# A change to a kernel

A Trainium2 kernel in raw Bass. Each change is traced through the code before it is run; then its result is given, and at the end why.

## The inputs

From the reference program:

~~~python
kernel_name = 'mk_conv_seq_d2_conv_nchw512_r2_0c22c0'
~~~

The reference program's inputs, by name, type and shape:

~~~text
x: float32 [4, 256, 32, 32]
L0_conv_Wb: float32 [256, 256]
L0_conv_Wc: float32 [256, 256]
L0_conv_Wd: float32 [256, 256]
L0_conv_gamma: float32 [1]
L1_conv_gamma: float32 [256]
L1_conv_beta: float32 [256]
L1_conv_wq: float32 [256, 256]
L1_conv_bq: float32 [256]
L1_conv_wk: float32 [256, 256]
L1_conv_bk: float32 [256]
L1_conv_wv: float32 [256, 256]
L1_conv_bv: float32 [256]
L1_conv_wp: float32 [256, 256]
L1_conv_bp: float32 [256]
~~~

## The kernel

This version passes the check below. Parts that the changes do not touch are left out, as marked.

~~~python
from contextlib import ExitStack
import concourse.bass as bass
from concourse import mybir
F32 = mybir.dt.float32
F32R = mybir.dt.float32r
ALU = mybir.AluOpType
ACT = mybir.ActivationFunctionType
AX_X = mybir.AxisListType.X
P = 128
IMAGES = 4
C = 256
KT = C // P
N = 1024
H = 512
NT = N // P
HEADS = 4
HD = C // HEADS
PAIRS = HEADS // 2
GROUP = C // 32
EPS = 1e-5
QSCALE = HD ** -0.5
T0_IMAGE = NT
T1_IMAGE = HEADS * NT
T1_BASE = IMAGES * T0_IMAGE
LAG = 2
FIRST_A = ["a0", "a1", "a2", "a3"]
D_STEPS = [1, 2, 4, 5]
# ... lines 28 to 33 left out
def ends(parts):
    return [g if isinstance(g, str) else g[0] for g in parts if isinstance(g, str) or g[1] == g[2] - 1]
D_GROUPS = ["d0", "d1", "d2", "d3"]
# ... lines 37 to 46 left out
GN_STEP = 13
AV_PARTS = 4
# ... lines 49 to 54 left out
PAIR_ENDS = ["prev_av7", "av1", "av3", "av5"]
WARM_UP = (10, 8)
SUM_BEHIND, PAIR_BEHIND = 1, 2
DVE_TILES = 1
EPILOGUE_AV, EPILOGUE_OUT = ["left_av", "right_av"], ["left_out", "right_out"]
SIDE = H // 2
NORM_STEPS0 = [3, 4, 5, 6]
NORM_STEPS1 = [5, 9, 13, 17]
X_HALVES = 2
def of_image(parts, first=False, last=False):
    def has(name):
        return not ((first and name.startswith("prev_")) or (last and name.startswith("next_"))
                    or (not first and name.startswith("first_")))
    return [g for g in parts if has(g if isinstance(g, str) else g[0])]
STRETCHES = {"first_a": (FIRST_A, 1), "layer0": (PARTS0, IMAGES - 1), "layer0_last": (PARTS0_LAST, 1),
# ... lines 70 to 89 left out
PLACES, BASES = place_groups()
class Plan:
    def __init__(self, stretch, repeat=0):
        self.names = ends(STRETCHES[stretch][0])
        self.places = PLACES[stretch]
        self.base = BASES[stretch] + len(self.names) * repeat
        self.first, self.last = stretch == "layer1_first", stretch == "layer1_last"
    def has(self, name):
        return name in self.names
    def number(self, name):
        return self.base + self.names.index(name)
    def bank(self, name):
        return self.places[name][0]
    def before(self, name):
        return self.base + self.places[name][1]
    def until(self, name, kinds):
        return sum(n.removeprefix("prev_").removeprefix("next_").removeprefix("first_").startswith(kinds)
                   for n in self.names[:self.names.index(name) + 1])
def plan0(i, last=False):
    return Plan("layer0_last") if last else Plan("layer0", i)
def plan1(i):
    if isinstance(i, int) and i == 0:
        return Plan("layer1_first")
    if isinstance(i, int) and i == IMAGES - 1:
        return Plan("layer1_last")
    return Plan("layer1", i - 1)
EXP_CREDIT = 2
TRANS_CREDIT = 4
SPLIT_CREDIT = 2
GROUP_CREDIT = 6
EVAC_CREDIT = 2
FREE_CREDIT = 1
BQ, BK, BV, BP, GNW, GNB, GAMMA = 0, 2, 4, 6, 8, 10, 12
NVEC = 13
GN_SETS = [(0, IMAGES - 1), (IMAGES - 1, IMAGES)]
WEIGHTS = ["b", "c", "d", "q", "k", "v", "p"]
LATER_WEIGHTS = WEIGHTS[2:]
def products(his, los):
    (ah, bh), (al, bl) = his, los
    return [(ah, bh), (al, bh), (ah, bl)]
def build(nc, x, weights, vecs, out):
    y_dram = nc.dram_tensor("y_scratch", (IMAGES, KT, P, N), F32, kind="Internal").ap()
    ctx = ExitStack()
    with ctx:
        def sb(name, shape, dt=F32, scope=ctx):
            return scope.enter_context(nc.sbuf_tensor(name, shape, dt))
        def sem(name):
            return ctx.enter_context(nc.semaphore(name))
        vec = sb("vec", [P, NVEC])
# ... lines 139 to 154 left out
        w_hi = {w: sb(f"w{w}_hi", [P, KT, C], F32R) for w in "dqkvp"}
        w_lo = {w: sb(f"w{w}_lo", [P, KT, C], F32R) for w in "dqkvp"}
        start = ExitStack()
        w_raw = {w: sb(f"w{w}_raw", [P, KT, C], F32, start) for w in "bc"}
        w_later = sb("w_later", [P, len(LATER_WEIGHTS), KT, C], F32, start)
        w_raw.update({w: w_later[:, n, :, :] for n, w in enumerate(LATER_WEIGHTS)})
        bc_hi = {w: sb(f"w{w}_hi", [P, KT, C], F32R, start) for w in "bc"}
        bc_lo = {w: sb(f"w{w}_lo", [P, KT, C], F32R, start) for w in "bc"}
# ... lines 163 to 179 left out
        sb("unused", [P, 3 * N], F32, layer0)
        d_hi = sb("d_hi", [P, NT, C], F32R, layer0)
        d_lo = sb("d_lo", [P, NT, C], F32R, layer0)
        y_out = sb("y_out", [P, 4, H], F32, layer0)
        layer0.close()
        q_st = sb("q_st", [P, HEADS, N], F32R)
        k_st = sb("k_st", [P, 2, HEADS, N], F32R)
        qk = sb("qk", [P, 2, 2, H], F32R)
        v_st = sb("v_st", [P, NT, HEADS, 2, HD], F32R)
        o_sum = sb("o_sum", [P, 2, H])
        o_hi = sb("o_hi", [P, KT, H], F32R)
        o_lo = sb("o_lo", [P, KT, H], F32R)
        y_res = sb("y_res", [P, 2, H])
        scores = ctx.enter_context(nc.psum_tensor("scores", [P, 2, N], F32))
        trans = ctx.enter_context(nc.psum_tensor("trans", [P, 2, H], F32))
        acc = ctx.enter_context(nc.psum_tensor("acc", [P, 2, H], F32))
        consts_ready = sem("consts_ready")
        vec_loaded = sem("vec_loaded")
        w_loaded = sem("w_loaded")
        later_loaded = sem("later_loaded")
        w_high = sem("w_high")
        w_split = sem("w_split")
        x_loaded = [sem("x_loaded0"), sem("x_loaded1")]
        x_high = sem("x_high")
        x_split = sem("x_split")
        res_loaded = sem("res_loaded")
        y_ready = sem("y_ready")
        y_stored = sem("y_stored")
        scores_ready = sem("scores_ready")
        max_ready = sem("max_ready")
        exp_ready = sem("exp_ready")
        rsum_ready = sem("rsum_ready")
        prob_ready = sem("prob_ready")
        last_prob_ready = sem("last_prob_ready")
        transposed = sem("transposed")
        pt_high = sem("pt_high")
        pt_split = sem("pt_split")
        acc_done = sem("acc_done")
        acc_high = sem("acc_high")
        acc_evac = sem("acc_evac")
        gn_chain = sem("gn_chain")
        gn_var_ready = sem("gn_var_ready")
        gn_root_ready = sem("gn_root_ready")
# ... lines 223 to 236 left out
        out_stored = sem("out_stored")
        pool_steps = sem("pool_steps")
        plan_first_a, plan_epilogue = Plan("first_a"), Plan("epilogue")
        CHUNK_DMA = 4 * 16
        QK_IMAGE = 4 * CHUNK_DMA
        def head_outputs(step):
            return [name for name in ends(step) if "av" in name]
        def other_groups(step):
            return [name for name in ends(step) if "av" not in name]
        def h_difference(engine, c):
            k, half = c // 2, c % 2
            cols = slice(half * H, (half + 1) * H)
            engine.tensor_tensor(h_lo[:, k, cols], y_in[:, k, half, :], h_hi[:, k, cols].bitcast(F32),
                                 ALU.subtract).then_inc(h_split, 1)
        def pair_difference(engine, pair):
            engine.tensor_tensor(o_lo[:, pair, :], o_sum[:, pair, :], o_hi[:, pair, :].bitcast(F32),
                                 ALU.subtract).then_inc(o_split, 1)
        def flat(ap):
            return ap.rearrange("p a b -> p (a b)")
        def pt_block(buf, half_slot, t, h):
            return buf[:, half_slot, 4 * h:4 * h + 4, (t % 4) * P:(t % 4 + 1) * P]
        def d_part(buf, n):
            return buf[:, 2 * n:2 * n + 2, :].rearrange("p a b -> p (a b)")
        def qk_bias(r):
            return vec[:, BK + r // 4:BK + r // 4 + 1] if r % 4 >= 2 else bq8[:, r // 4:r // 4 + 1]
        block = ctx.enter_context(nc.Block())
        @block.sync
        def _(sp):
            for s in (y_stored, out_stored, *qk_stacked):
                sp.sem_inc(s, FREE_CREDIT)
            for w in "bc":
                sp.dma_start(w_raw[w][:, :, :], weights[w].rearrange("(k p) c -> p k c", p=P)).then_inc(w_loaded, 16)
            def load_x(i):
                for half in range(X_HALVES):
                    cols = slice(half * H, (half + 1) * H)
                    sp.dma_start(x_raw[:, :, cols], x[i, :, :, cols].rearrange("k p n -> p k n")).then_inc(x_loaded[half], 16)
            load_x(0)
            sp.dma_start(vec[:, :], vecs).then_inc(vec_loaded, 16)
            sp.dma_start(w_later[:, :, :, :].rearrange("p w k c -> p (w k) c"),
                         weights["later"].rearrange("w p c -> p w c")).then_inc(later_loaded, 16)
            def evacuated(plan, name):
                sp.wait_ge(acc_evac, EVAC_CREDIT + plan.number(name) + 1)
            def restack(plan, name):
                r = int(name[-1])
# ... lines 281 to 283 left out
                for n in range(2):
                    head, rows = 2 * pair + n, slice(n * HD, (n + 1) * HD)
                    for u in range(2):
                        if is_k:
                            dst, src = k_st[u * HD:(u + 1) * HD, :, head, cols], qk[rows, slot, :, :]
                        else:
                            dst, src = q_st[u * HD:(u + 1) * HD, head, cols], qk[rows, slot, u, :]
                        sp.dma_start(dst.bitcast(F32), src.bitcast(F32)).then_inc(qk_stacked[slot], 16)
            def load_y(i):
                sp.dma_start(y_in[:, :, :, :], y_dram[i].rearrange("k p (a n) -> p k a n", a=2)).then_inc(y_loaded, 16)
            def image0(i, last):
                plan = plan0(i, last)
                sp.wait_ge(y_stored, FREE_CREDIT + i * 64)
                for a in range(4):
                    sp.dma_start(y_out[:, a, :], x[i, a % 2, :, (a // 2) * H:(a // 2 + 1) * H]).then_inc(res_loaded, 16)
                if last:
                    load_y(0)
                else:
                    sp.wait_ge(x_split, X_HALVES * (i + 1))
                    load_x(i + 1)
                for name in plan.names:
                    if name.startswith("next_qk"):
                        restack(plan, name)
                    elif name.startswith("av"):
                        a = int(name[-1])
                        sp.wait_ge(y_ready, 4 * i + a + 1)
                        sp.dma_start(y_dram[i, a % 2, :, (a // 2) * H:(a // 2 + 1) * H], y_out[:, a, :])\
                            .then_inc(y_stored, 16)
# ... lines 312 to 314 left out
            def load_residual(i, half):
                sp.wait_ge(out_stored, FREE_CREDIT + 64 * i + 32 * half)
                for o in range(2):
                    sp.dma_start(y_res[:, o, :], y_dram[i, o, :, half * H:(half + 1) * H]).then_inc(yres_loaded, 16)
            def store(plan, name, i):
                n = int(name[-1])
                evacuated(plan, name)
                sp.dma_start(out[i, n % 2, :, (n // 2) * H:(n // 2 + 1) * H], y_res[:, n % 2, :]).then_inc(out_stored, 16)
            def image1(i):
                plan = plan1(i)
                if plan.first:
                    restack(plan, "first_qk6")
                    sp.wait_ge(y_stored, FREE_CREDIT + IMAGES * 64)
                restack(plan, "qk7")
                if not plan.last:
                    sp.wait_ge(h_split, 4 * i + 4)
                    load_y(i + 1)
                if not plan.first:
                    store(plan, "prev_out2", i - 1)
                    store(plan, "prev_out3", i - 1)
                load_residual(i, 0)
                for name in plan.names:
                    if name.startswith("next_qk"):
                        restack(plan, name)
                    elif name.startswith("out"):
                        store(plan, name, i)
                load_residual(i, 1)
            image1(0)
            with sp.Fori(1, IMAGES - 1) as i:
                image1(i)
            image1(IMAGES - 1)
            for side, name in enumerate(EPILOGUE_OUT):
                cols = slice(side * SIDE, (side + 1) * SIDE)
                evacuated(plan_epilogue, name)
                sp.dma_start(out[IMAGES - 1, :, :, H:2 * H][:, :, cols].rearrange("k p n -> p k n"),
                             y_res[:, :, cols]).then_inc(out_stored, 16)
            sp.wait_ge(out_stored, FREE_CREDIT + IMAGES * 64)
        @block.gpsimd
        def _(pool):
            pool.sem_inc(o_split, FREE_CREDIT)
            nc.gpsimd.memset(ident[:, :], 0.0).then_inc(consts_ready, 1)
            nc.gpsimd.memset(gavg[:, :], 1.0 / GROUP).then_inc(consts_ready, 1)
            pool.wait_ge(consts_ready, 2)
            nc.gpsimd.affine_select(out=ident[:, :], in_=ident[:, :], compare_op=ALU.not_equal, fill=1.0,
                                    base=0, pattern=[[-1, P]], channel_multiplier=1).then_inc(consts_ready, 1)
            groups = gavg[:, :].rearrange("p (g c) -> p g c", c=GROUP)
            nc.gpsimd.affine_select(out=groups, in_=groups, compare_op=ALU.is_ge, fill=0.0, base=0,
                                    pattern=[[-GROUP, P // GROUP], [0, GROUP]], channel_multiplier=1).then_inc(consts_ready, 1)
            nc.gpsimd.memset(minus_half[:, :, :], -0.5).then_inc(consts_ready, 1)
            pool.wait_ge(consts_ready, 5)
            nc.gpsimd.affine_select(out=groups, in_=groups, compare_op=ALU.is_ge, fill=0.0, base=GROUP - 1,
                                    pattern=[[GROUP, P // GROUP], [0, GROUP]], channel_multiplier=-1).then_inc(consts_ready, 1)
            def wait_scalar(semaphore, value):
                pool.wait_ge(semaphore, value)
                pool.sem_inc(pool_steps, 1)
            def normalise(t0, t):
                wait_scalar(rsum_ready, t0 + t + 1)
                p = prob[:, t % 2, :]
                nc.gpsimd.tensor_scalar(p, p, rsum[:, t % 2:t % 2 + 1], 1.0, ALU.mult, ALU.mult)\
                    .then_inc(prob_ready, 1)
            def norm_chunk(n, c):
                k, half = c // 2, c % 2
                if c == 0:
                    wait_scalar(y_loaded, 16 * n + 16)
                    wait_scalar(gn_affine, n + 1)
                y = y_in[:, k, half, :]
                nc.gpsimd.tensor_scalar(y, y, gn_now[:, k:k + 1], gn_now[:, KT + k:KT + k + 1],
                                        ALU.mult, ALU.add).then_inc(h_full, 1)
            def norm_chunk_low(n, c):
                pool.wait_ge(h_high, 4 * n + c + 1)
                h_difference(nc.gpsimd, c)
            def norm_squares(n):
                images = slice(*GN_SETS[n])
                pool.wait_ge(gn_dev_ready, n + 1)
                nc.gpsimd.tensor_tensor(gn_sqdev[:, images, :], gn_dev[:, images, :], gn_dev[:, images, :],
                                        ALU.mult).then_inc(gn_squared, 1)
            def norm_root(n):
                images = slice(*GN_SETS[n])
                pool.wait_ge(gn_var_ready, n + 1)
                nc.gpsimd.tensor_tensor(gn_root[:, images, :], gn_var[:, images, :], minus_half[:, images, :],
                                        ALU.pow).then_inc(gn_root_ready, 1)
            def norm_step(n, s):
                if s - 2 in NORM_STEPS1:
                    norm_chunk_low(n, NORM_STEPS1.index(s - 2))
                if s in NORM_STEPS1:
                    norm_chunk(n, NORM_STEPS1.index(s))
# ... lines 401 to 412 left out
            def pair_low(i, j):
                pool.wait_ge(o_high, 4 * i + j // 2 + 1)
                pair_difference(nc.gpsimd, (j // 2) % 2)
            def pairs_of(i, names):
                for name in names:
                    if name in PAIR_ENDS:
                        pair_low(i - 1 if name == "prev_av7" else i, int(name[-1]))
            def image1(i):
                plan = plan1(i)
                for s in range(T1_IMAGE):
                    if s + 1 < T1_IMAGE - DVE_TILES or not plan.last:
                        normalise(T1_BASE + T1_IMAGE * i, s + 1)
                    if plan.first and s == GN_STEP + SUM_BEHIND:
                        norm_squares(1)
                    if plan.first and s == 17:
                        norm_root(1)
                    if not plan.last:
                        norm_step(i + 1, s)
                    if s >= PAIR_BEHIND:
                        pairs_of(i, [name for name in head_outputs(STEPS1[s - PAIR_BEHIND]) if plan.has(name)])
# ... lines 433 to 437 left out
        def _(act):
            act.sem_inc(exp_ready, EXP_CREDIT)
            def wait_acc(number):
                act.wait_ge(acc_done, GROUP_CREDIT + number + 1)
            def exp(t0, t):
                act.wait_ge(max_ready, t0 + t + 1)
                act.wait_ge(transposed, TRANS_CREDIT + 2 * (t0 + t) - 2)
                nc.scalar.activation(prob[:, t % 2, :], scores[:, t % 2, :], ACT.Exp,
                                     bias=negmax[:, t % 2:t % 2 + 1], scale=1.0,
                                     accum_out=rowsum[:, t % 2:t % 2 + 1]).then_inc(exp_ready, 1)
            def trans_high(t0, t, av_before):
                if t % 4 == 0 and av_before is not None:
                    wait_acc(av_before)
                for h in range(2):
                    act.wait_ge(transposed, TRANS_CREDIT + 2 * (t0 + t) + h + 1)
                    nc.scalar.activation(pt_block(pt_hi, (t // 4) % 2, t, h),
                                         trans[:, h, :].rearrange("p (j n) -> p j n", n=P),
                                         ACT.Copy).then_inc(pt_high, 1)
            def weight_high(w):
                nc.scalar.activation(flat(w_hi[w]), flat(w_raw[w]), ACT.Copy,
                                     scale=QSCALE if w == "q" else 1.0).then_inc(w_high, 1)
            def x_part_high(i, half):
                act.wait_ge(x_loaded[half], 16 * i + 16)
                cols = slice(half * H, (half + 1) * H)
                nc.scalar.activation(x_hi[:, :, cols], x_raw[:, :, cols], ACT.Copy).then_inc(x_high, 1)
            def high(dst, plan, name):
                wait_acc(plan.number(name))
                nc.scalar.activation(dst, acc[:, plan.bank(name), :], ACT.Copy).then_inc(acc_high, 1)
            def a_high(plan, name):
                a = int(name[-1])
                high(a_hi[:, a % 2, (a // 2) * H:(a // 2 + 1) * H], plan, name)
            act.wait_ge(w_loaded, 2 * 16)
            weight_high("b")
            weight_high("c")
            for ct in range(KT):
                wait_acc(ct)
                nc.scalar.activation(wk_hi[:, ct, :], acc[:, ct, 0:C], ACT.Copy).then_inc(acc_high, 1)
            x_part_high(0, 0)
            x_part_high(0, 1)
            act.wait_ge(later_loaded, 16)
            for name, w in zip(FIRST_A, LATER_WEIGHTS):
                a_high(plan_first_a, name)
                weight_high(w)
            weight_high(LATER_WEIGHTS[-1])
            def chunk_high(plan, name, i):
                r = int(name[-1])
                act.wait_ge(qk_stacked[r % 2], FREE_CREDIT + QK_IMAGE * i + CHUNK_DMA * (r // 2))
                wait_acc(plan.number(name))
                nc.scalar.activation(qk[:, r % 2, 0, :], acc[:, plan.bank(name), :], ACT.Identity,
                                     bias=qk_bias(r), scale=1.0).then_inc(acc_high, 1)
            def norm_chunk_high(n, c):
                k, half = c // 2, c % 2
                act.wait_ge(h_full, 4 * n + c + 1)
                nc.scalar.activation(h_hi[:, k, half * H:(half + 1) * H], y_in[:, k, half, :], ACT.Copy)\
                    .then_inc(h_high, 1)
            def image0(i, last):
                plan, t0 = plan0(i, last), T0_IMAGE * i
                def trans(t):
                    before = BASES["layer0"] + len(LAYER0) * (i - 1) + LAYER0.index("av3" if t >= 4 else "av1")
                    trans_high(t0, t, before)
# ... lines 498 to 522 left out
            def values_high(plan, name):
                v = int(name[-1])
                wait_acc(plan.number(name))
                for j in range(2):
                    ins = nc.scalar.activation(
                        v_st[:, 2 * v + j, :, 0, :],
                        acc[:, plan.bank(name), j * C:(j + 1) * C].rearrange("p (h d) -> p h d", d=HD), ACT.Copy)
                ins.then_inc(acc_high, 1)
            def output_rows(plan, name, i):
                j = int(name[-1])
                pair = (j // 2) % 2
                rows = slice((j % 2) * HD, (j % 2 + 1) * HD)
                wait_acc(plan.number(name))
                if j % 2 == 0:
                    act.wait_ge(o_split, FREE_CREDIT + 4 * i + max(j // 2 - 1, 0))
                nc.scalar.activation(o_sum[rows, pair, :], acc[HD:2 * HD, plan.bank(name), :], ACT.Identity,
                                     bias=vec[rows, BV + pair:BV + pair + 1], scale=1.0).then_inc(o_part, 1)
            def pair_high(plan, name, i):
                pair = (int(name[-1]) // 2) % 2
                act.wait_ge(acc_evac, EVAC_CREDIT + plan.number(name) + 1)
                nc.scalar.activation(o_hi[:, pair, :], o_sum[:, pair, :], ACT.Copy).then_inc(o_high, 1)
            def pairs_of(plan, step, i):
                for name in ends(step):
                    if plan.has(name) and name in PAIR_ENDS:
                        pair_high(plan, name, i - 1 if name == "prev_av7" else i)
# ... lines 548 to 562 left out
            def image1(i):
                plan, t1 = plan1(i), T1_BASE + T1_IMAGE * i
                for s in range(T1_IMAGE):
                    j = s // 4
                    if j >= 2:
                        before = plan.number(f"av{j - 2}")
                    elif plan.first:
                        before = None
                    elif j == 1:
                        before = plan.number("prev_av7")
                    else:
                        before = plan.base - (LAYER1[::-1].index("av6") + 1)
                    if s >= SUM_BEHIND:
                        evacuate(plan, head_outputs(STEPS1[s - SUM_BEHIND]), i)
                    if s >= PAIR_BEHIND:
                        pairs_of(plan, STEPS1[s - PAIR_BEHIND], i)
                    if plan.last and s == T1_IMAGE - 1:
                        evacuate(plan, head_outputs(STEPS1[s]), i)
                    trans_high(t1, s, before)
                    if s + LAG < T1_IMAGE or not plan.last:
                        exp(t1, s + LAG)
                    if not plan.last and s - 1 in NORM_STEPS1:
                        norm_chunk_high(i + 1, NORM_STEPS1.index(s - 1))
                    evacuate(plan, other_groups(STEPS1[s]), i)
                if not plan.last:
                    evacuate(plan, head_outputs(STEPS1[T1_IMAGE - 1]), i)
# ... lines 589 to 592 left out
            for side, name in enumerate(EPILOGUE_AV):
                cols = slice(side * SIDE, (side + 1) * SIDE)
                wait_acc(plan_epilogue.number(name))
                nc.scalar.activation(o_sum[HD:2 * HD, 1, cols], acc[HD:2 * HD, plan_epilogue.bank(name), 0:SIDE],
                                     ACT.Identity, bias=vec[HD:2 * HD, BV + 1:BV + 2], scale=1.0).then_inc(o_part, 1)
                act.wait_ge(acc_evac, EVAC_CREDIT + plan_epilogue.number(name) + 1)
                nc.scalar.activation(o_hi[:, 1, cols], o_sum[:, 1, cols], ACT.Copy).then_inc(o_high, 1)
        @block.vector
        def _(dve):
            dve.sem_inc(acc_evac, EVAC_CREDIT)
            dve.sem_inc(pt_split, SPLIT_CREDIT)
            def row_max(t0, t):
                dve.wait_ge(scores_ready, t0 + t + 1)
                nc.vector.tensor_reduce(negmax[:, t % 2:t % 2 + 1], scores[:, t % 2, :], AX_X, ALU.max,
                                        negate=True).then_inc(max_ready, 1)
            def recip(t0, t):
                dve.wait_ge(exp_ready, EXP_CREDIT + t0 + t + 1)
                nc.vector.reciprocal(rsum[:, t % 2:t % 2 + 1], rowsum[:, t % 2:t % 2 + 1]).then_inc(rsum_ready, 1)
            def normalise_last(t0, t):
                dve.wait_ge(rsum_ready, t0 + t + 1)
                p = prob[:, t % 2, :]
                nc.vector.tensor_scalar(p, p, rsum[:, t % 2:t % 2 + 1], 1.0, ALU.mult, ALU.mult)\
                    .then_inc(last_prob_ready, 1)
            def trans_low(t0, t):
                for h in range(2):
                    dve.wait_ge(pt_high, 2 * (t0 + t) + h + 1)
                    slot = (t // 4) % 2
                    nc.vector.tensor_tensor(pt_block(pt_lo, slot, t, h),
                                            trans[:, h, :].rearrange("p (j n) -> p j n", n=P),
                                            pt_block(pt_hi, slot, t, h).bitcast(F32),
                                            ALU.subtract).then_inc(pt_split, 1)
            def wait_acc(number):
                dve.wait_ge(acc_done, GROUP_CREDIT + number + 1)
            links = [0]
            def link(instructions):
                for ins in instructions:
                    ins.then_inc(gn_chain, 1)
                links[0] += len(instructions)
                dve.wait_ge(gn_chain, links[0])
            def norm_channels(n):
                first, end = GN_SETS[n]
                for m in range(KT * first, KT * end):
                    nc.vector.bn_aggr(gn_mv[:, m // KT, m % KT, :], y_stats[:, m * 12:(m + 1) * 12])\
                        .then_inc(gn_stats, 1)
            def norm_deviations(n, plan, name="gn0"):
                images = slice(*GN_SETS[n])
                size = GN_SETS[n][1] - GN_SETS[n][0]
                avg = acc[:, plan.bank(name), 0:size * KT * 2].rearrange("p (i k v) -> p i k v", k=KT, v=2)
                wait_acc(plan.number(name))
                nc.vector.tensor_copy(gn_mean[:, images, :], avg[:, :, :, 0]).then_inc(gn_chain, 1)
                links[0] += 1
                nc.vector.tensor_copy(gn_var[:, images, :], avg[:, :, :, 1]).then_inc(acc_evac, 1)
                dve.wait_ge(gn_chain, links[0])
                nc.vector.tensor_tensor(gn_dev[:, images, :], gn_mv[:, images, :, 0], gn_mean[:, images, :],
                                        ALU.subtract).then_inc(gn_dev_ready, 1)
            def norm_variance(n, plan, name="gn1"):
                images = slice(*GN_SETS[n])
                size = GN_SETS[n][1] - GN_SETS[n][0]
                dev = acc[:, plan.bank(name), 0:size * KT].rearrange("p (i k) -> p i k", k=KT)
                wait_acc(plan.number(name))
                dve.wait_ge(acc_evac, EVAC_CREDIT + plan.number(name.replace("1", "0")) + 1)
                nc.vector.scalar_tensor_tensor(gn_var[:, images, :], dev, EPS, gn_var[:, images, :],
                                               ALU.add, ALU.add).then_inc(acc_evac, 1)
                dve.wait_ge(acc_evac, EVAC_CREDIT + plan.number(name) + 1)
                dve.sem_inc(gn_var_ready, 1)
            def norm_affine(n):
# ... lines 659 to 665 left out
                link([nc.vector.tensor_tensor(gn_scale[:, m, KT:2 * KT], vec[:, GNB:GNB + KT],
                                              gn_scale[:, m, KT:2 * KT], ALU.subtract) for m in images])
            def norm_low(c):
                dve.wait_ge(h_high, c + 1)
                h_difference(nc.vector, c)
            def norm_next(m):
                nc.vector.tensor_copy(gn_now[:, :], gn_scale[:, m, :]).then_inc(gn_affine, 1)
            def weight_low(w):
                dve.wait_ge(w_high, WEIGHTS.index(w) + 1)
                nc.vector.scalar_tensor_tensor(flat(w_lo[w]), flat(w_raw[w]), QSCALE if w == "q" else 1.0,
                                               flat(w_hi[w]).bitcast(F32), ALU.mult, ALU.subtract).then_inc(w_split, 1)
            def x_part_low(i, half):
                dve.wait_ge(x_high, X_HALVES * i + half + 1)
                cols = slice(half * H, (half + 1) * H)
                nc.vector.tensor_tensor(x_lo[:, :, cols], x_raw[:, :, cols], x_hi[:, :, cols].bitcast(F32),
                                        ALU.subtract).then_inc(x_split, 1)
            def low(lo, hi, plan, name, highs):
                dve.wait_ge(acc_high, highs)
                nc.vector.tensor_tensor(lo, acc[:, plan.bank(name), :], hi.bitcast(F32),
                                        ALU.subtract).then_inc(acc_evac, 1)
            def a_low(plan, name, highs):
                a = int(name[-1])
                cols = slice((a // 2) * H, (a // 2 + 1) * H)
                low(a_lo[:, a % 2, cols], a_hi[:, a % 2, cols], plan, name, highs)
            weight_low("b")
            weight_low("c")
            for ct in range(KT):
                dve.wait_ge(acc_high, ct + 1)
                nc.vector.tensor_tensor(wk_lo[:, ct, :], acc[:, ct, 0:C], wk_hi[:, ct, :].bitcast(F32),
                                        ALU.subtract).then_inc(acc_evac, 1)
            x_part_low(0, 0)
            x_part_low(0, 1)
            for n, (name, w) in enumerate(zip(FIRST_A, LATER_WEIGHTS)):
                a_low(plan_first_a, name, KT + n + 1)
                weight_low(w)
            weight_low(LATER_WEIGHTS[-1])
            dve.wait_ge(vec_loaded, 16)
            nc.vector.tensor_scalar(bq8[:, :], vec[:, BQ:BQ + 2], QSCALE, None, ALU.mult).then_inc(w_split, 1)
            HIGH0 = KT + len(FIRST_A)
            KINDS0, KINDS1 = ("d", "a0", "a1", "a2", "a3", "qk"), ("v", "qk")
            HIGH_IMAGE0 = plan0(0).until(LAYER0[-1], KINDS0)
            HIGH_LAYER0 = HIGH0 + HIGH_IMAGE0 * (IMAGES - 1) + plan0(IMAGES - 1, True).until("next_qk5", KINDS0)
            HIGH_IMAGE1 = plan1(1).until(plan1(1).names[-1], KINDS1)
            def chunk_low(plan, name, highs):
                r = int(name[-1])
                dve.wait_ge(acc_high, highs)
                nc.vector.scalar_tensor_tensor(qk[:, r % 2, 1, :], acc[:, plan.bank(name), :], qk_bias(r),
                                               qk[:, r % 2, 0, :].bitcast(F32),
                                               ALU.add, ALU.subtract).then_inc(acc_evac, 1)
            def image0(i, last):
                plan, t0 = plan0(i, last), T0_IMAGE * i
                highs = HIGH0 + HIGH_IMAGE0 * i
                def result(a):
                    if a == 0:
                        dve.wait_ge(res_loaded, 64 * i + 64)
                    wait_acc(plan.number(f"av{a}"))
                    nc.vector.scalar_tensor_tensor(y_out[:, a, :], acc[:, plan.bank(f"av{a}"), :],
                                                   vec[:, GAMMA:GAMMA + 1], y_out[:, a, :],
                                                   ALU.mult, ALU.add).then_inc(acc_evac, 1)
                    dve.wait_ge(acc_evac, EVAC_CREDIT + plan.number(f"av{a}") + 1)
                    col = ((i * KT + a % 2) * 2 + a // 2) * 6
                    nc.vector.bn_stats(y_stats[:, bass.ds(col, 6)], y_out[:, a, :]).then_inc(y_ready, 1)
                if last:
                    dve.wait_ge(y_ready, 4 * (IMAGES - 1))
# ... lines 730 to 773 left out
            def values_low(plan, name, highs):
                v = int(name[-1])
                dve.wait_ge(acc_high, highs)
                for j in range(2):
                    ins = nc.vector.tensor_tensor(
                        v_st[:, 2 * v + j, :, 1, :],
                        acc[:, plan.bank(name), j * C:(j + 1) * C].rearrange("p (h d) -> p h d", d=HD),
                        v_st[:, 2 * v + j, :, 0, :].bitcast(F32), ALU.subtract)
                ins.then_inc(acc_evac, 1)
            def output_add(plan, name, i):
                j = int(name[-1])
                pair = (j // 2) % 2
                rows = slice((j % 2) * HD, (j % 2 + 1) * HD)
                dve.wait_ge(o_part, 8 * i + j + 1)
                nc.vector.tensor_tensor(o_sum[rows, pair, :], acc[0:HD, plan.bank(name), :],
                                        o_sum[rows, pair, :], ALU.add).then_inc(acc_evac, 1)
            def result(plan, name, i):
                n = int(name[-1])
                o = n % 2
                wait_acc(plan.number(name))
                dve.wait_ge(yres_loaded, 64 * i + 32 * (n // 2) + 32)
                nc.vector.scalar_tensor_tensor(y_res[:, o, :], acc[:, plan.bank(name), :],
                                               vec[:, BP + o:BP + o + 1], y_res[:, o, :],
                                               ALU.add, ALU.add).then_inc(acc_evac, 1)
            def evacuate(plan, names, i, highs_before):
                for name in names:
# ... lines 800 to 818 left out
            def image1(i):
                plan, t1 = plan1(i), T1_BASE + T1_IMAGE * i
                highs = HIGH_LAYER0 + (0 if plan.first else 1 + HIGH_IMAGE1 * i)
                for s in range(T1_IMAGE):
                    if s + 1 < T1_IMAGE or not plan.last:
                        recip(t1, s + 1)
                        if plan.last and s + 1 >= T1_IMAGE - DVE_TILES:
                            normalise_last(t1, s + 1)
                    late = plan.first and s < AV_PARTS
                    if s >= SUM_BEHIND and not late:
                        evacuate(plan, other_groups(STEPS1[s - SUM_BEHIND]), i, highs)
                    if s + LAG < T1_IMAGE or not plan.last:
                        row_max(t1, s + LAG)
                    if s >= SUM_BEHIND and late:
                        evacuate(plan, other_groups(STEPS1[s - SUM_BEHIND]), i, highs)
                    if plan.last and s == T1_IMAGE - 1:
                        evacuate(plan, head_outputs(STEPS1[s]), i, highs)
                    trans_low(t1, s)
                    if s >= SUM_BEHIND:
                        evacuate(plan, head_outputs(STEPS1[s - SUM_BEHIND]), i, highs)
                    if s == 1 and not plan.last:
                        dve.wait_ge(h_split, 4 * i + 4)
                        norm_next(i + 1)
                    if s == 18 and plan.first:
                        norm_affine(1)
                if not plan.last:
                    evacuate(plan, ends(STEPS1[T1_IMAGE - 1]), i, highs)
            image1(0)
            with dve.Fori(1, IMAGES - 1) as i:
                image1(i)
            image1(IMAGES - 1)
            for side, name in enumerate(EPILOGUE_AV):
                cols = slice(side * SIDE, (side + 1) * SIDE)
                dve.wait_ge(o_part, 8 * IMAGES + side)
                nc.vector.tensor_tensor(o_sum[HD:2 * HD, 1, cols], acc[0:HD, plan_epilogue.bank(name), 0:SIDE],
                                        o_sum[HD:2 * HD, 1, cols], ALU.add).then_inc(acc_evac, 1)
                dve.wait_ge(o_high, 4 * IMAGES + side)
                nc.vector.tensor_tensor(o_lo[:, 1, cols], o_sum[:, 1, cols], o_hi[:, 1, cols].bitcast(F32),
                                        ALU.subtract).then_inc(side_split, 1)
            dve.wait_ge(yres_loaded, 64 * IMAGES)
            for side, name in enumerate(EPILOGUE_OUT):
                cols = slice(side * SIDE, (side + 1) * SIDE)
                wait_acc(plan_epilogue.number(name))
                for o in range(KT):
                    ins = nc.vector.scalar_tensor_tensor(
                        y_res[:, o, cols], acc[:, plan_epilogue.bank(name), o * SIDE:(o + 1) * SIDE],
                        vec[:, BP + o:BP + o + 1], y_res[:, o, cols], ALU.add, ALU.add)
                ins.then_inc(acc_evac, 1)
        @block.tensor
        def _(pe):
            pe.sem_inc(transposed, TRANS_CREDIT)
            pe.sem_inc(acc_done, GROUP_CREDIT)
            def run(dst, pairs, starts=True, stops=True):
                for n, (w, m) in enumerate(pairs):
                    ins = nc.tensor.matmul(dst, w, m, start=(starts and n == 0),
                                           stop=(stops and n == len(pairs) - 1))
                return ins
            def bank_free(plan, name):
                pe.wait_ge(acc_evac, EVAC_CREDIT + plan.before(name) + 1)
            def group(plan, name, pairs, cols=slice(0, H), part=0, parts=1):
                if part == 0:
                    bank_free(plan, name)
                size = len(pairs) // parts
                ins = run(acc[:, plan.bank(name), cols], pairs[part * size:(part + 1) * size],
                          part == 0, part == parts - 1)
                if part == parts - 1:
                    ins.then_inc(acc_done, 1)
            def evacuated(number):
                pe.wait_ge(acc_evac, EVAC_CREDIT + number + 1)
            def over_k(w, m):
                return [pair for k in range(KT)
                        for pair in products((w(0, k), m(0, k)), (w(1, k), m(1, k)))]
            def transpose_tile(t0, t, last=False):
                if last and t >= T1_IMAGE - DVE_TILES:
                    pe.wait_ge(last_prob_ready, t - (T1_IMAGE - DVE_TILES) + 1)
                else:
                    pe.wait_ge(prob_ready, t0 + t + 1)
                for h in range(2):
                    pe.wait_ge(pt_split, 2 * (t0 + t) + h + 1)
                    for b in range(4):
                        j = 4 * h + b
                        ins = nc.tensor.transpose(trans[:, h, b * P:(b + 1) * P],
                                                  prob[:, t % 2, j * P:(j + 1) * P], ident[:, :])
                    ins.then_inc(transposed, 1)
            w = lambda name: (lambda part, k, cols: (w_hi, w_lo)[part][name][:, k, cols])
            wb, wc, wd, wq, wk, wv, wp = (w(n) for n in "bcdqkvp")
            abc = lambda part, k, cols: (wk_hi, wk_lo)[part][:, k, cols]
            col = lambda n, size: slice(n * size, (n + 1) * size)
            def warm_up(times):
                for _ in range(times):
                    nc.tensor.matmul(trans[:, 0, 0:P], ident[:, :], ident[:, :], start=True, stop=True)
            pe.wait_ge(consts_ready, 3)
            warm_up(WARM_UP[0])
            pe.wait_ge(w_split, 2)
            for ct in range(KT):
                run(acc[:, ct, 0:C], over_k(lambda part, k: wb(part, k, col(ct, P)),
                                            lambda part, k: wc(part, k, slice(0, C)))).then_inc(acc_done, 1)
            pe.wait_ge(consts_ready, 6)
            warm_up(WARM_UP[1])
            evacuated(1)
            def a_group(plan, name):
                a = int(name[-1])
                group(plan, name, over_k(lambda part, k: abc(part, k, col(a % 2, P)),
                                         lambda part, k: (x_hi, x_lo)[part][:, k, col(a // 2, H)]))
            for n, name in enumerate(FIRST_A):
                rows, cols = col(n % 2, P), col(n // 2, H)
                dst = acc[:, plan_first_a.bank(name), :]
                pe.wait_ge(x_high, n // 2 + 1)
                bank_free(plan_first_a, name)
                run(dst, [(abc(part, k, rows), x_hi[:, k, cols]) for k in range(KT) for part in range(2)], stops=False)
                pe.wait_ge(x_split, n // 2 + 1)
                run(dst, [(abc(0, k, rows), x_lo[:, k, cols]) for k in range(KT)], starts=False).then_inc(acc_done, 1)
            h_part = lambda part, k, cols: (h_hi, h_lo)[part][:, k, cols]
            def chunk(plan, name, part=0, parts=1):
                r = int(name[-1])
                wt = wk if r % 4 >= 2 else wq
                group(plan, name, over_k(lambda part, k: wt(part, k, col(r // 4, P)),
                                         lambda part, k: h_part(part, k, col(r % 2, H))),
                      part=part, parts=parts)
            def norm_group(plan, name, n, src, width):
                first, end = GN_SETS[n]
                rhs = src[:, first:end].rearrange("p i k v -> p (i k v)" if width == 2 else "p i k -> p (i k)")
                group(plan, name, [(gavg[:, :], rhs)], slice(0, (end - first) * KT * width))
            def two_tiles(plan, name, n, source, weight):
                bank_free(plan, name)
                for j in range(2):
                    ins = run(acc[:, plan.bank(name), col(j, C)],
                              over_k(lambda part, k: source(part, k, col(2 * n + j, P)),
                                     lambda part, k: weight(part, k, slice(0, C))))
                ins.then_inc(acc_done, 1)
            def scores1(i, t1, s):
                head, tile = (s // 4) % 4, 4 * (s // 16) + s % 4
                if s in (0, 8):
                    for slot in range(2):
                        pe.wait_ge(qk_stacked[slot], FREE_CREDIT + QK_IMAGE * i + CHUNK_DMA * (2 if s == 0 else 4))
                pe.wait_ge(exp_ready, t1 + s + 1)
                for mh in range(2):
                    ins = run(scores[:, s % 2, col(mh, H)],
                              [(q_st[:, head, col(tile, P)], k_st[:, part, head, col(mh, H)]) for part in range(2)])
                ins.then_inc(scores_ready, 1)
            def image0(i, last):
                plan, t0 = plan0(i, last), T0_IMAGE * i
                def scores0(s):
                    pe.wait_ge(exp_ready, t0 + s + 1)
                    for mh in range(2):
                        ins = run(scores[:, s % 2, col(mh, H)],
                                  over_k(lambda part, k: (a_hi, a_lo)[part][:, k, col(s, P)],
                                         lambda part, k: (x_hi, x_lo)[part][:, k, col(mh, H)]))
                    ins.then_inc(scores_ready, 1)
                def values(n, part, parts):
                    half, ct = n // 2, n % 2
# ... lines 970 to 976 left out
                def project_d(n):
                    if n == 0:
                        pe.wait_ge(w_split, len(WEIGHTS) + 1)
                    two_tiles(plan, f"d{n}", n, lambda part, k, cols: (x_hi, x_lo)[part][:, k, cols], wd)
                for s in range(T0_IMAGE):
# ... lines 982 to 1017 left out
            def project_v(plan, name):
                two_tiles(plan, name, int(name[-1]), h_part, wv)
            def values(plan, name, part, parts, t1):
                j = int(name[-1])
                if part == 0:
                    pe.wait_ge(pt_split, SPLIT_CREDIT + 2 * t1 + 8 * (j + 1))
                if name == "av0":
                    evacuated(plan.number(f"v{part}"))
                group(plan, name, [(v_st[:, b, j % 4, :, :].rearrange("p v d -> p (v d)"), src[:, j % 2, b, :])
                                   for b in range(NT) for src in (pt_hi, pt_lo)], part=part, parts=parts)
            def project_out(plan, name, i, part, parts):
                n = int(name[-1])
                if n % 2 == 0:
                    pe.wait_ge(o_split, FREE_CREDIT + 4 * i + n + (1 if part + 1 < parts else 2))
                group(plan, name, over_k(lambda part, k: wp(part, k, col(n % 2, P)),
                                         lambda part, k: (o_hi, o_lo)[part][:, k, :]), part=part, parts=parts)
            def run_groups(plan, step, i, t1):
                for g in step:
# ... lines 1036 to 1056 left out
                    else:
                        project_out(plan, name, i, part, parts)
            def side_values(side, part=0, parts=1):
                if part == 0:
                    pe.wait_ge(pt_split, SPLIT_CREDIT + 2 * (T1_BASE + T1_IMAGE * IMAGES - 2 * (1 - side)))
                group(plan_epilogue, EPILOGUE_AV[side], [
                    (v_st[:, b, HEADS - 1, :, :].rearrange("p v d -> p (v d)"), src[:, 1, b, col(side, SIDE)])
                    for b in range(NT) for src in (pt_hi, pt_lo)], slice(0, SIDE), part, parts)
            def image1(i):
                plan, t1 = plan1(i), T1_BASE + T1_IMAGE * i
                for s in range(T1_IMAGE):
                    if plan.first and s == 0:
                        run_groups(plan, STEPS1[s], i, t1)
                    if s + LAG < T1_IMAGE:
                        scores1(i, t1, s + LAG)
                    elif not plan.last:
                        scores1(i + 1, t1 + T1_IMAGE, s + LAG - T1_IMAGE)
                    groups_first = plan.last and s >= T1_IMAGE - 2
                    if groups_first:
                        run_groups(plan, STEPS1[s], i, t1)
                    if plan.last and s == T1_IMAGE - 1:
                        side_values(0, 0, 2)
                    transpose_tile(t1, s, plan.last)
                    if not (plan.first and s == 0) and not groups_first:
                        run_groups(plan, STEPS1[s], i, t1)
            image1(0)
            with pe.Fori(1, IMAGES - 1) as i:
                image1(i)
            image1(IMAGES - 1)
            side_values(0, 1, 2)
            side_values(1)
            pe.wait_ge(o_split, FREE_CREDIT + 4 * IMAGES - 1)
            for side, name in enumerate(EPILOGUE_OUT):
                pe.wait_ge(side_split, side + 1)
                bank_free(plan_epilogue, name)
                for o in range(KT):
                    ins = run(acc[:, plan_epilogue.bank(name), col(o, SIDE)],
                              over_k(lambda part, k: wp(part, k, col(o, P)),
                                     lambda part, k: (o_hi, o_lo)[part][:, k, col(side, SIDE)]))
                ins.then_inc(acc_done, 1)
_IN = {"x": "x", "b": "L0_conv_Wb", "c": "L0_conv_Wc", "d": "L0_conv_Wd", "q": "L1_conv_wq",
       "k": "L1_conv_wk", "v": "L1_conv_wv", "p": "L1_conv_wp"}
def kernel(**inputs):
    import numpy as np
    import concourse.bacc as bacc
    from concourse.bass_utils import run_bass_kernel_spmd
    x = np.ascontiguousarray(inputs["x"])
    arrays = {
        "in_x": x.reshape(IMAGES, KT, P, N),
    }
    for w in "bc":
        arrays[f"in_w{w}"] = np.ascontiguousarray(inputs[_IN[w]])
    arrays["in_wlater"] = np.ascontiguousarray(
        np.stack([np.asarray(inputs[_IN[w]]).T for w in LATER_WEIGHTS]).reshape(-1, P, C))
    columns = [np.asarray(inputs[n]).reshape(KT, P).T for n in (
        "L1_conv_bq", "L1_conv_bk", "L1_conv_bv", "L1_conv_bp", "L1_conv_gamma", "L1_conv_beta")]
    columns.append(np.broadcast_to(np.asarray(inputs["L0_conv_gamma"]).reshape(1, 1), (P, 1)))
    arrays["in_vecs"] = np.ascontiguousarray(np.concatenate(columns, axis=1))
    nc = bacc.Bacc("TRN2", target_bir_lowering=False, num_devices=1)
    t = {n: nc.dram_tensor(n, a.shape, F32, kind="ExternalInput").ap() for n, a in arrays.items()}
    out = nc.dram_tensor("out_0", (IMAGES, KT, P, N), F32, kind="ExternalOutput").ap()
    build(nc, t["in_x"], {w: t[f"in_w{w}"] for w in ("b", "c", "later")}, t["in_vecs"], out)
    r = run_bass_kernel_spmd(nc, [arrays], core_ids=[0])
    return r.results[0]["out_0"].reshape(IMAGES, C, 32, 32)
~~~

## The check

Each version is built for the chip and then run in the instruction-level simulator with its race detector on. The run must end, and the outputs must be finite and agree with the reference within bounds. A version can fail by a data race, a semaphore race, a deadlock, NaN or inf, wrong values, a read of memory that it has not written, or a refusal by the build. The simulator fills memory that was never written with NaN and refuses most reads of bytes that still belong to an earlier tile. The race detector takes semaphore waits and drains, with what follows from them, as order. Queue order serves between TensorE's matmuls and transposes, except in the row-tile case below; on another engine it does not order a compute instruction's write after an earlier compute instruction's read, whatever the distance. It also counts as data races, when nothing orders them, two engines on one PSUM bank and 32-partition quadrant, reads included; two matmuls from different row tiles of one tiling mode into one bank and quadrant; and two Pool instructions in which different Q7 cores both read or both write the same 16 partitions, the cores being counted from each operand's start partition. A wait on an engine's compute instruction covers its earlier compute instructions. Most reads of SBUF or PSUM bytes last written under another tensor's name are refused, padding included.

## Change 1, to the kernel above

~~~diff
--- before.py
+++ after.py
@@ -198,6 +198,10 @@
         w_loaded = sem("w_loaded")
         later_loaded = sem("later_loaded")
         w_high = sem("w_high")
+        first_high = sem("first_high")
+        first_split = sem("first_split")
+        last_out = sem("last_out")
+        last_result = sem("last_result")
         w_split = sem("w_split")
         x_loaded = [sem("x_loaded0"), sem("x_loaded1")]
         x_high = sem("x_high")
@@ -345,10 +349,11 @@
             image1(IMAGES - 1)
             for side, name in enumerate(EPILOGUE_OUT):
                 cols = slice(side * SIDE, (side + 1) * SIDE)
-                evacuated(plan_epilogue, name)
-                sp.dma_start(out[IMAGES - 1, :, :, H:2 * H][:, :, cols].rearrange("k p n -> p k n"),
-                             y_res[:, :, cols]).then_inc(out_stored, 16)
-            sp.wait_ge(out_stored, FREE_CREDIT + IMAGES * 64)
+                for o in range(KT):
+                    sp.wait_ge(last_result, KT * side + o + 1)
+                    sp.dma_start(out[IMAGES - 1, o, :, H + side * SIDE:H + (side + 1) * SIDE], y_res[:, o, cols])\
+                        .then_inc(out_stored, 16)
+            sp.wait_ge(out_stored, FREE_CREDIT + IMAGES * 64 + 2 * 16)
         @block.gpsimd
         def _(pool):
             pool.sem_inc(o_split, FREE_CREDIT)
@@ -467,8 +472,10 @@
                 a = int(name[-1])
                 high(a_hi[:, a % 2, (a // 2) * H:(a // 2 + 1) * H], plan, name)
             act.wait_ge(w_loaded, 2 * 16)
-            weight_high("b")
-            weight_high("c")
+            for k in range(KT):
+                for w in "bc":
+                    nc.scalar.activation(w_hi[w][:, k, :], w_raw[w][:, k, :], ACT.Copy)\
+                        .then_inc(first_high if k == 0 else w_high, 1)
             for ct in range(KT):
                 wait_acc(ct)
                 nc.scalar.activation(wk_hi[:, ct, :], acc[:, ct, 0:C], ACT.Copy).then_inc(acc_high, 1)
@@ -687,8 +694,11 @@
                 a = int(name[-1])
                 cols = slice((a // 2) * H, (a // 2 + 1) * H)
                 low(a_lo[:, a % 2, cols], a_hi[:, a % 2, cols], plan, name, highs)
-            weight_low("b")
-            weight_low("c")
+            for k in range(KT):
+                for n, w in enumerate("bc"):
+                    dve.wait_ge(first_high if k == 0 else w_high, n + 1)
+                    nc.vector.tensor_tensor(w_lo[w][:, k, :], w_raw[w][:, k, :], w_hi[w][:, k, :].bitcast(F32),
+                                            ALU.subtract).then_inc(first_split if k == 0 else w_split, 1)
             for ct in range(KT):
                 dve.wait_ge(acc_high, ct + 1)
                 nc.vector.tensor_tensor(wk_lo[:, ct, :], acc[:, ct, 0:C], wk_hi[:, ct, :].bitcast(F32),
@@ -858,12 +868,11 @@
             dve.wait_ge(yres_loaded, 64 * IMAGES)
             for side, name in enumerate(EPILOGUE_OUT):
                 cols = slice(side * SIDE, (side + 1) * SIDE)
-                wait_acc(plan_epilogue.number(name))
                 for o in range(KT):
-                    ins = nc.vector.scalar_tensor_tensor(
-                        y_res[:, o, cols], acc[:, plan_epilogue.bank(name), o * SIDE:(o + 1) * SIDE],
-                        vec[:, BP + o:BP + o + 1], y_res[:, o, cols], ALU.add, ALU.add)
-                ins.then_inc(acc_evac, 1)
+                    dve.wait_ge(last_out, KT * side + o + 1)
+                    nc.vector.scalar_tensor_tensor(
+                        y_res[:, o, cols], scores[:, side, o * H:o * H + SIDE],
+                        vec[:, BP + o:BP + o + 1], y_res[:, o, cols], ALU.add, ALU.add).then_inc(last_result, 1)
         @block.tensor
         def _(pe):
             pe.sem_inc(transposed, TRANS_CREDIT)
@@ -909,10 +918,17 @@
                     nc.tensor.matmul(trans[:, 0, 0:P], ident[:, :], ident[:, :], start=True, stop=True)
             pe.wait_ge(consts_ready, 3)
             warm_up(WARM_UP[0])
-            pe.wait_ge(w_split, 2)
-            for ct in range(KT):
-                run(acc[:, ct, 0:C], over_k(lambda part, k: wb(part, k, col(ct, P)),
-                                            lambda part, k: wc(part, k, slice(0, C)))).then_inc(acc_done, 1)
+            for k in range(KT):
+                if k == 0:
+                    pe.wait_ge(first_split, 2)
+                else:
+                    pe.wait_ge(w_split, 2)
+                for ct in range(KT):
+                    ins = run(acc[:, ct, 0:C], products((wb(0, k, col(ct, P)), wc(0, k, slice(0, C))),
+                                                        (wb(1, k, col(ct, P)), wc(1, k, slice(0, C)))),
+                              k == 0, k == KT - 1)
+                    if k == KT - 1:
+                        ins.then_inc(acc_done, 1)
             pe.wait_ge(consts_ready, 6)
             warm_up(WARM_UP[1])
             evacuated(1)
@@ -1088,12 +1104,10 @@
             pe.wait_ge(o_split, FREE_CREDIT + 4 * IMAGES - 1)
             for side, name in enumerate(EPILOGUE_OUT):
                 pe.wait_ge(side_split, side + 1)
-                bank_free(plan_epilogue, name)
                 for o in range(KT):
-                    ins = run(acc[:, plan_epilogue.bank(name), col(o, SIDE)],
-                              over_k(lambda part, k: wp(part, k, col(o, P)),
-                                     lambda part, k: (o_hi, o_lo)[part][:, k, col(side, SIDE)]))
-                ins.then_inc(acc_done, 1)
+                    run(scores[:, side, o * H:o * H + SIDE],
+                        over_k(lambda part, k: wp(part, k, col(o, P)),
+                               lambda part, k: (o_hi, o_lo)[part][:, k, col(side, SIDE)])).then_inc(last_out, 1)
 _IN = {"x": "x", "b": "L0_conv_Wb", "c": "L0_conv_Wc", "d": "L0_conv_Wd", "q": "L1_conv_wq",
        "k": "L1_conv_wk", "v": "L1_conv_wv", "p": "L1_conv_wp"}
 def kernel(**inputs):
~~~

### Trace

1. Hunks in order.
- Semaphores: four new, `first_high`, `first_split`, `last_out`, `last_result`.
- SP epilogue: four stores of `y_res[:, o, cols]` gated on `last_result`; final `out_stored` wait grows by 32.
- ACT start: b and c high copies per k; k=0 increments `first_high`, k=1 `w_high`.
- DVE start: low parts per k; k=0 increments `first_split`, k=1 `w_split`.
- DVE epilogue: reads `scores[:, side, o*H:o*H+SIDE]` after `last_out`, increments `last_result`; `wait_acc` and the `acc_evac` increment are removed.
- PE start: k outer, ct inner into `acc[:, ct, 0:C]`.
- PE epilogue: writes `scores` instead of `acc`; `bank_free` and the `acc_done` increment are removed.

2. Do `w_hi["b"]` and `w_hi["c"]` exist, given `for w in "dqkvp"`? The old `weight_high("b")` used the same keys; the lines that merge `bc_hi` are left out (163 to 179). The writers stay ACT for hi and DVE for lo, under the same names. Slices `[:, k, :]` are [128, 256], SBUF, all starting at partition 0. The Trainium skill, VectorE: DVE Perf Modes, warns of a hang for two SBUF inputs starting in different quadrants; both inputs of the new `tensor_tensor` start in quadrant 0.

3. ACT counts. After `act.wait_ge(w_loaded, 2 * 16)`: b k0 gives `first_high`=1, c k0 gives 2, b k1 gives `w_high`=1, c k1 gives 2. Later `weight_high` of d, q, k, v, p gives 3 to 7. `weight_low("d")` waits `WEIGHTS.index("d") + 1` = 3, "p" waits 7. These match. Only ACT increments `w_high`, so every wait value has one meeting increment.

4. DVE counts. k0: b waits `first_high>=1`, c waits 2; k1: b waits `w_high>=1`, c waits 2. Each wait is on the copy that wrote the `w_hi` slice being read. `w_raw` is covered through ACT's wait on `w_loaded`. `w_split` reaches 2 after c k1, 7 after p, 8 after `bq8`; `pe.wait_ge(w_split, len(WEIGHTS) + 1)` = 8 still holds. The old form computed raw*1.0 - hi; the new one raw - hi, the same value.

5. PE start. k=0 waits `first_split>=2`, which follows lo b k0 and lo c k0, and through them both hi slices. k=1 waits `w_split>=2`. Sequence: k0 ct0 three matmuls with start on the first, k0 ct1 likewise, k1 ct0 three with no start then `acc_done`=7, k1 ct1 then `acc_done`=8. Do the two open groups clear each other's bits? `acc` is [P, 2, H] fp32, so `acc[:, ct]` is 512*4 = 2048 bytes, one bank per ct. The Trainium skill, PSUM — Partial Sum Buffer, states that a first matmul clears written-bits only in the bank holding its output. Bank ct0 keeps its bits when ct1 starts. `products` gives (b hi, c hi), (b lo, c hi), (b hi, c lo), as `over_k` did per k. ACT's `wait_acc(0)` needs 6+0+1 = 7, met by the last matmul into bank ct0; the matmuls still running go to bank ct1, a different bank from the one ACT reads. `wait_acc(1)` needs 8.

6. Banks in the new epilogue. `scores` is [P, 2, N] fp32, 8192 bytes per partition, four banks. Offsets in bytes: (side 0, o 0) 0, (0, 1) 2048, (1, 0) 4096, (1, 1) 6144. Each output is 256 columns, 1024 bytes, alone in its bank, with start on the first of six matmuls. DVE reads bank (0,0) after `last_out>=1` while PE writes (0,1); reads (0,1) after 2 while PE may write (1,0); and so to 4. No bank is shared between PE and DVE at one time. The DVE op has one PSUM tensor input, as allowed. The bytes were last written under the name `scores` by these matmuls.

7. Are earlier readers of `scores` finished before PE overwrites it? Slot `side` was last filled by tile 30 (slot 0) and tile 31 (slot 1) of the last image. Readers: `row_max` on DVE and `exp` on ACT. `exp` waits `max_ready`, so it follows `row_max`. For tile 30, with `DVE_TILES` = 1: `transpose_tile` waits `prob_ready >= t0+31`, from Pool `normalise`, which waits `rsum_ready`, from `recip`, which waits `exp_ready >= EXP_CREDIT + t0 + t + 1`. For tile 31: `pe.wait_ge(last_prob_ready, 1)`, from `normalise_last`, which waits `rsum_ready`, again after `recip` and `exp`. In Pool the wait is followed by `pool.sem_inc(pool_steps, 1)` and then the `tensor_scalar`; the wait still precedes it on that sequencer. Independently, `side_values(1)` waits `pt_split >= 2 + 2*(32+128)` = 322, the last `trans_low`, which follows ACT's `pt_high` for tile 31; ACT issued `exp` of tile 31 at s=29, earlier, and a wait on an engine's compute instruction covers its earlier compute instructions. Both slots are free before the epilogue matmuls.

8. What went with the removed `bank_free(plan_epilogue, name)`? It ordered PE's write after evacuation of an `acc` bank, which is no longer written here. Did it also order the reads of `o_hi` and `o_lo`? Pair 0 is covered by `pe.wait_ge(o_split, FREE_CREDIT + 4*IMAGES - 1)` = 16, pair 1 by `side_split >= side+1`, whose DVE op waited `o_high >= 16+side`. Rows 0:64 of pair 1 enter through `o_sum`, read by the same ops. For side 0 PE reads columns 0:256 while ACT and DVE write 256:512, disjoint SBUF bytes. Both waits remain in place.

9. Removed `acc_done` and `acc_evac` increments for `left_out` and `right_out`. Their printed consumers were DVE's `wait_acc` and SP's `evacuated(plan_epilogue, name)`, both replaced. ACT's epilogue waits only on `EPILOGUE_AV` numbers. Do those numbers shift? In the old PE order both av groups were issued before both out groups, so they keep their counts; `place_groups` is left out. The last ACT wait, for `right_av`, is met by DVE's add, which is unchanged.

10. DVE neighbours. Before the new ops stands `dve.wait_ge(yres_loaded, 64 * IMAGES)` = 256, kept, so `y_res` holds the residual of the last half. The four ops read and write `y_res[:, o, cols]`, four disjoint regions of 256 columns. The preceding `o_lo` op touches none of them. SP's store for (side, o) waits `last_result` 1, 2, 3, 4, each the op that wrote exactly that region; a store of (0,0) overlaps only DVE writes to other regions.

11. `out_stored`. Per image four stores give 64. Before the epilogue: 3*64 + 32 for out0 and out1 of image 3 = 224, plus credit 1 = 225. Old: two stores gave 257 = 1 + 256, agreeing with the constant. New: four stores give 289 = 1 + 256 + 32. The last earlier wait, `load_residual(3, 1)`, needs 1+192+32 = 225 and is passed by SP before any epilogue store is issued, so no new increment can meet it. Destinations `out[3, o, :, 512+256*side : ...]` are [128, 256], cover columns 512 to 1023 for both o, and match `wp(part, k, col(o, P))`, bias `BP + o` and `col(side, SIDE)`.

12. Cycles. PE side 0 needs `side_split>=1`; DVE issues both side splits before waiting on `last_out`, and those need only av groups PE has already issued. At the start ACT depends on the load, DVE on ACT, PE on DVE. No cycle forms.

13. Weighing. No step led to a fault. The riskiest new access is PE's overwrite of `scores[:, 1, ...]` after `exp` of tile 31, closed by `pe.wait_ge(last_prob_ready, ...)` in `transpose_tile` and again by the `pt_split` wait in `side_values`. The interleaved start groups sit in separate banks, and all counts agree. The version is expected to pass.

Verdict before the run: it passes the check (chance of passing: 91 in 100).

### Result

The version passed the check. It also gave the right result on a Trainium2 chip.

## Why change 1 passed

A near version failed with a data race:

~~~text
PsumBankConflict: PSUM bank conflict (core 0): DVE READ(acc) and the earlier PE WRITE(acc) both use PSUM bank 6, partitions 0-31, and nothing orders them: the earlier instruction is PE instruction #3890 and engine DVE is only synchronized with PE instructions through #3884.
Prior Instruction I-7901 :  PE Matmult out=[dt.float32@acc_set+256:[[1024, 128], [1, 256]]] in=[dt.float32r@o_lo_set+512:[[1024, 128], [1, 256]], dt.float32r@wp_hi_set+384:[[512, 128], [1, 128]]] start_tensor_calc=False stop_tensor_calc=True tile_size=(128, 128) tile_position=(0, 0)  update:S[last_out]++1
[cut]
~~~

From that version to this one:

~~~diff
--- before.py
+++ after.py
@@ -872,5 +872,5 @@
                     dve.wait_ge(last_out, KT * side + o + 1)
                     nc.vector.scalar_tensor_tensor(
-                        y_res[:, o, cols], acc[:, plan_epilogue.bank(name), o * SIDE:(o + 1) * SIDE],
+                        y_res[:, o, cols], scores[:, side, o * H:o * H + SIDE],
                         vec[:, BP + o:BP + o + 1], y_res[:, o, cols], ALU.add, ALU.add).then_inc(last_result, 1)
         @block.tensor
@@ -1105,7 +1105,6 @@
             for side, name in enumerate(EPILOGUE_OUT):
                 pe.wait_ge(side_split, side + 1)
-                bank_free(plan_epilogue, name)
                 for o in range(KT):
-                    run(acc[:, plan_epilogue.bank(name), col(o, SIDE)],
+                    run(scores[:, side, o * H:o * H + SIDE],
                         over_k(lambda part, k: wp(part, k, col(o, P)),
                                lambda part, k: (o_hi, o_lo)[part][:, k, col(side, SIDE)])).then_inc(last_out, 1)
~~~

The deciding rule comes from the Trainium skill, PSUM — Partial Sum Buffer: two engines must not touch one bank and quadrant together, even at different addresses. The finer `last_out` handshake lets DVE read output o=0 while PE still writes o=1, so each output needs its own bank.

`scores[:, side, o * H:o * H + SIDE]` supplies that. With 4096 bytes per slot and 2048 per `H`, the four outputs start at bytes 0, 2048, 4096 and 6144.

The near version kept `acc[:, plan_epilogue.bank(name), col(o, SIDE)]`, two 1024-byte halves of one bank. Its message shows a PE matmul to `acc_set+256`, the o=1 half, carrying `last_out`++, and a DVE read of `acc` in bank 6, ordered only through PE #3884 while the write is #3890. The gap of six equals one `over_k` group, KT times three products. The read is likely the o=0 one, released by the earlier `last_out` increment; the message is cut before naming it. Message and skill page agree.

The original kernel packed both halves into one bank too, but DVE's `wait_acc(plan_epilogue.number(name))` waited for `acc_done`, incremented after both groups.

Overwriting `scores` is safe because `pe.wait_ge(last_prob_ready, ...)` follows `exp` of tile 31 through `recip` and `normalise_last`.

The trace in hindsight. Step 6 decided it: four outputs in four separate banks of `scores`, the exact point on which the near version failed. Step 7 supplied the order that replaces `bank_free`. Step 2 rested on the left-out lines that give `w_hi` and `w_lo` the keys "b" and "c", step 9 on the left-out `place_groups`, and step 8 partly on the left-out `evacuate` for rows 0:64 of pair 1. The pass settles all three for this version. Step 13 ranked the overwrite of `scores` as the riskiest access; the near run points instead at the bank layout under the per-output handshake.

To carry over. When a wait on a whole PSUM group is split into one semaphore step per output, compute the byte offset of each output and check that the one being read and the one still being written lie in different 2 KiB banks or quadrants.
